# A change to a kernel

A Trainium2 kernel in raw Bass. Each change is traced through the code before it is run; then its result is given, and at the end why.

## The inputs

From the reference program:

~~~python
kernel_name = 'mk_gps_d2_gnn_r16_015d8a'
~~~

The reference program's inputs, by name, type and shape:

~~~text
x: float32 [6250, 256]
src: int32 [100000]
dst: int32 [100000]
edge_weight: float32 [100000]
L0_gnn_W1: float32 [256, 512]
L0_gnn_b1: float32 [512]
L0_gnn_W2: float32 [512, 256]
L0_gnn_b2: float32 [256]
L0_mix_Wq: float32 [256, 256]
L0_mix_Wk: float32 [256, 256]
L0_mix_Wv: float32 [256, 256]
L0_mix_Wm: float32 [256, 256]
L0_mix_W1: float32 [512, 512]
L0_mix_W2: float32 [512, 256]
L0_mix_g1: float32 [256]
L0_mix_b1: float32 [256]
L0_mix_g2: float32 [256]
L0_mix_b2: float32 [256]
L0_ffn_router_w: float32 [32, 256]
L0_ffn_router_b: float32 [32]
L0_ffn_W1: float32 [32, 256, 64]
L0_ffn_b1: float32 [32, 64]
L0_ffn_W2: float32 [32, 64, 256]
L0_ffn_b2: float32 [32, 256]
L1_gnn_weight: float32 [256, 256]
L1_mix_Wq: float32 [4, 256, 256]
L1_mix_Wk: float32 [4, 256, 256]
L1_mix_Wv: float32 [4, 256, 256]
L1_mix_Wo: float32 [4, 256, 256]
L1_mix_bo: float32 [4, 256]
L1_mix_ln1_g: float32 [4, 256]
L1_mix_ln1_b: float32 [4, 256]
L1_mix_W1: float32 [4, 256, 1024]
L1_mix_b1: float32 [4, 1024]
L1_mix_W2: float32 [4, 1024, 256]
L1_mix_b2: float32 [4, 256]
L1_mix_ln2_g: float32 [4, 256]
L1_mix_ln2_b: float32 [4, 256]
L1_ffn_router_w1: float32 [256, 128]
L1_ffn_router_b1: float32 [128]
L1_ffn_router_w2: float32 [128, 6]
L1_ffn_router_b2: float32 [6]
L1_ffn_expert_w1: float32 [6, 256, 256]
L1_ffn_expert_b1: float32 [6, 256]
L1_ffn_expert_w2: float32 [6, 256, 256]
L1_ffn_expert_b2: float32 [6, 256]
L1_ffn_expert_w3: float32 [6, 256, 256]
L1_ffn_expert_b3: float32 [6, 256]
~~~

## The kernel

This version passes the check below. Parts that the changes do not touch are left out, as marked.

~~~python
from contextlib import ExitStack
import concourse.bass as bass
from concourse import mybir
from concourse.alu_op_type import AluOpType as ALU
F32 = mybir.dt.float32
BF16 = mybir.dt.bfloat16
I32 = mybir.dt.int32
U32 = mybir.dt.uint32
ACT = mybir.ActivationFunctionType
AX = mybir.AxisListType
N, D, E = 6250, 256, 100000
T = 125
NT = N // T
# ... lines 14 to 20 stand in the diff
HEADS, DH = 8, 32
LAYERS = 4
# ... lines 23 to 26 left out
SCALE = DH ** -0.25
LOWEST = -3.0e38
# ... lines 29 to 36 stand in the diff
    return [">" + x for x in names]
KINDS = {
# ... lines 39 to 81 left out
class Stages:
    def __init__(self, sem, engine):
        self.sem, self.base, self.names, self.ahead = sem, {}, {}, {}
        self.phase, self.next, self.begun = None, 0, 0
        at = 0
# ... lines 87 to 93 left out
    def done(self, phase, stage, i, s=1):
        names, early = self.names[phase], self.ahead[phase]
        if stage in early:
            if first(i):
                return self.sem, self.base[phase] + 2 * early.index(stage) + s + 1
            i = i - 1
        at = self.base[phase] + 2 * len(early) + 2 * names.index(stage) + s + 1
        return self.sem, i * (2 * len(names)) + at
    def add(self, phase, stage, slots, s=None):
# ... lines 103 to 106 left out
        if self.begun < 2 * len(early):
            assert early[self.begun // 2] == stage, stage
            self.begun += n
            return self.sem, n
# ... lines 111 to 121 left out
        return self.sem, n + skipped
    def all(self, phase):
        return self.sem, self.base[phase]
class Transfers:
    def __init__(self, sems, phases):
        self.sems, self.phases = sems, phases
    def done(self, phase, i, s):
        before = self.phases.index(phase) * (NP - s)
        return self.sems[s], 16 * i + 16 * (before + 1)
# ... lines 131 to 153 left out
def pairs_ahead(engine, load, store):
# ... lines 155 to 157 left out
    with engine.Fori(1, NP - 2) as i:
# ... lines 159 to 163 left out
def first(i):
    return isinstance(i, int) and i == 0
def build(nc, a, out):
    ctx = ExitStack()
    with ctx:
        def sb(name, shape, dt=F32):
            return ctx.enter_context(nc.sbuf_tensor("sb_" + name, shape, dt))
        def sem(name):
            return ctx.enter_context(nc.semaphore(name))
        def dram(name, shape, dt=F32):
            return nc.dram_tensor("scratch_" + name, shape, dt).ap()
# ... lines 175 to 181 stand in the diff
        agg_all = sb("AGG", [128, NT * (D + 1)])
        XM = xm_all[0:T, :].rearrange("p (t n) -> p t n", n=D)
        AGG = agg_all[0:T, :].rearrange("p (t n) -> p t n", n=D + 1)
        work = {n: sb("work_" + n, [128, 2, 512]) for n in ("XC", "ZT", "QT", "KT", "TM", "FT", "QF")}
        VT = sb("VT", [T, 2, 2, 2, 129])
        HT = sb("HT", [128, 2, 8, CH])
        W0 = sb("W0", [128, 2048])
        W1 = sb("W1", [128, 4096])
        rows = sb("rows", [128, RING, D + 1])
# ... lines 191 to 204 stand in the diff
        MM = sb("MM", [128, 2, D])
        rowA, rowB = sb("rowA", [T, D]), sb("rowB", [T, D])
        rowR, rowS = sb("rowR", [T, NEXP]), sb("rowS", [T, NEXP1])
        STAT, MV = sb("STAT", [T, 2, 2, 6]), sb("MV", [T, 2, 2, 2])
        RV, RY, RT = (sb(n, [T, 2, 2]) for n in ("RV", "RY", "RT"))
        DN = sb("DN", [T, 2, 16])
        KM = sb("KM", [128, 2, 2])
        NM, NEG, AL, RUN = (sb(n, [128, 2]) for n in ("NM", "NEG", "AL", "RUN"))
        LG, OH = sb("LG", [T, 2, 2, NEXP]), sb("OH", [T, 2, 2, NEXP])
        MX, IXF = sb("MX", [T, 2, 2, 8]), sb("IXF", [T, 2, 2, 8])
        IX = sb("IX", [T, 2, 2, 8], U32)
        LM, GD, GA, GB = (sb(n, [T, 2, 2]) for n in ("LM", "GD", "GA", "GB"))
        DG, DY, DT = (sb(n, [T, NT]) for n in ("DG", "DY", "DT"))
        zero = sb("zero", [T, 1])
        grT, gendT = sb("grT", [NT, 1]), sb("gendT", [NT, 1])
# ... lines 220 to 223 left out
        col_at, at = {}, 0
        for name, source in vectors.items():
# ... lines 226 to 230 left out
        cols = sb("cols", [128, at])
# ... lines 232 to 247 left out
        bank = [ctx.enter_context(nc.psum_tensor(f"bank{n}", [128, 512], F32)) for n in range(8)]
        PA, PB, PC = ([bank[3 * s + n] for s in range(2)] for n in range(3))
        PSUMS = bank[6:8]
# ... lines 251 to 254 left out
        def part(region, at, k, n):
            return region[:, at:at + k * n].rearrange("p (k n) -> p k n", k=k)
# ... lines 257 to 259 left out
        w0_gnn1, w0_gnn2 = part(W0, 0, 2, 512), part(W0, 1024, 4, D)
        w1_gnn = part(W0, 0, 2, D)
        w0_m, w0_mix1, w0_mix2 = part(W1, 0, 2, D), part(W1, 512, 4, 512), part(W1, 2560, 4, D)
        w1_up, w1_down = part(W1, 0, 2, 1024), part(W1, 2048, 8, D)
        w0_up, w0_down = part(agg_all, 0, 2, NEXP * HEXP), part(agg_all, 4096, 16, D)
# ... lines 265 to 269 left out
        bexp0 = W1[0:NEXP, 2048:2048 + D]
        bexp1 = W1[0:NEXP1, 0:D]
        GT = W1[0:8, 256:256 + 2 * CH].rearrange("p (s n) -> p s n", s=2)
        P8, G1, G2 = (W1[0:T, at:at + 32].rearrange("p (s t e) -> p s t e", s=2, t=2) for at in (768, 800, 832))
        vector_rows, router_rows = HT[0:n_cols, 1, 0, 0:128], HT[0:NEXP, 1, 2:4, 0:128]
        w0_router = sb("w0_router", [128, 2, NEXP])
        w1_exp = [[part(W1, 1024 + 512 * (2 * m + e), 2, D) if e < 2 else part(agg_all, 512 * (NEXP1 * m + e), 2, D)
# ... lines 277 to 292 stand in the diff
        def transfers(name, phases):
            return Transfers([sem(f"{name}_{s}") for s in range(2)], phases)
# ... lines 295 to 304 left out
        weights_loaded = {p: sem("weights_" + p.replace(".", "_")) for p in PHASES}
        weights_loaded["rest"] = sem("weights_rest")
        weight_loads = {}
        consts_loaded = sem("consts_loaded")
        consts_made = sem("consts_made")
        consts_turned = sem("consts_turned")
        edges_loaded = sem("edges_loaded")
        blanked = sem("blanked")
        context_step = sem("context_step")
        sort_step = sem("sort_step")
# ... lines 315 to 322 stand in the diff
        onehot_made = sem("onehot_made")
        group_added = sem("group_added")
        agg_zeroed = sem("agg_zeroed")
        degree_step = sem("degree_step")
        def wait(engine, mark):
            engine.wait_ge(*mark)
        def hold(engine):
            engine.nop(nofuse=True)
# ... lines 331 to 337 left out
                        wait(engine, mark)
        CONTEXTS = ["A0"] + [f"A1.{n}" for n in range(LAYERS)]
# ... lines 340 to 350 stand in the diff
            def load(phase, *moves):
                for dst, source in moves:
                    sp.dma_start(dst, source).then_inc(weights_loaded[phase], 16)
# ... lines 354 to 363 stand in the diff
                if len(v.shape) == 2:
                    v = v.rearrange("l n -> (l n)")
# ... lines 366 to 372 left out
            def load_a0(i, slots):
                for s in slots:
                    if not first(i):
                        wait(sp, dve_done.done("A0", "z", i - 1, s))
                    sp.dma_start(XC[s], tiles(a["x"])[:, bass.ds(4 * i + 2 * s, 2), :])\
# ... lines 378 to 397 left out
            def load_b0(i, slots):
                for s in slots:
                    if not first(i):
                        wait(sp, pe_done.done("B0", "qT", i - 1, s))
                    sp.dma_start(QT[s], tiles(q0_d)[:, bass.ds(4 * i + 2 * s, 2), :])\
                        .then_inc(q_loaded.sems[s], 16)
                for s in slots:
                    if not first(i):
                        wait(sp, pe_done.done("B0", "h1", i - 1, s))
                    sp.dma_start(FT[s], xT_d[bass.ds(2 * i + s, 1), :, :].rearrange("u p (k n) -> p (u k) n", k=2))\
                        .then_inc(f_loaded.sems[s], 16)
                for s in slots:
                    if not first(i):
                        wait(sp, dve_done.done("B0", "r", i - 1, s))
                    sp.dma_start(ZT[s], tiles(xn0_d)[:, bass.ds(4 * i + 2 * s, 2), :])\
                        .then_inc(z_loaded.sems[s], 16)
                    sp.dma_start(XC[s], tiles(a["x"])[:, bass.ds(4 * i + 2 * s, 2), :])\
                        .then_inc(x_loaded.sems[s], 16)
            def store_b0(i, slots):
                for s in slots:
                    wait(sp, dve_done.done("B0", "r", i, s))
# ... lines 419 to 430 stand in the diff
            def load_c0a(i, slots):
                for s in slots:
                    if not first(i):
                        wait(sp, dve_done.done("C0a", "h", i - 1, s))
                    sp.dma_start(ZT[s], tiles(xn0_d)[:, bass.ds(4 * i + 2 * s, 2), :])\
                        .then_inc(z_loaded.sems[s], 16)
                for s in slots:
                    if not first(i):
                        wait(sp, dve_done.done("C0a", "x1", i - 1, s))
                    sp.dma_start(XC[s], tiles(r_d)[:, bass.ds(4 * i + 2 * s, 2), :])\
# ... lines 441 to 447 left out
            sp.dma_start(pos1_again, pos1_d).then_inc(unspilled, 16)
            sp.dma_start(rec1_again, rec1_d).then_inc(unspilled, 16)
# ... lines 450 to 517 left out
        def _(pool):
# ... lines 519 to 533 left out
            made(nc.gpsimd.memset(srec[:], 0.0))
            pool.wait_ge(consts_made, 8)
            made(nc.gpsimd.memset(srec[:, :, 1:2], -1.0))
            pool.wait_ge(consts_made, 9)
            for e in range(2):
                pool.dma_start(sorted_d[e].rearrange("(p t) c -> p t c", p=128), srec[:]).then_inc(blanked, 16)
            made(nc.gpsimd.iota(iota_t[:], pattern=[[1, T]], base=0, channel_multiplier=0,
                                allow_small_or_imprecise_dtypes=True))
            made(nc.gpsimd.iota(iota32[:], pattern=[[1, NEXP]], base=0, channel_multiplier=0,
# ... lines 543 to 546 left out
            pool.wait_ge(consts_made, 14)
            for h in range(4):
# ... lines 549 to 604 stand in the diff
                wait(pool, mark)
            gather(0, xn0_d)
# ... lines 607 to 618 left out
        def _(act):
            def move(dst, source, func=ACT.Copy, **k):
                return nc.scalar.activation(dst, source, func, **k)
            act.wait_ge(consts_turned, 1)
            move(cols[:], PC[0][:, 0:n_cols]).then_inc(consts_turned, 1)
# ... lines 624 to 681 left out
            def copy_turned(i, slots):
                for s in slots:
# ... lines 684 to 686 left out
                    move(QF[s], pfeat(PSUMS[s])).then_inc(*act_done.add("C0b", "zT", slots, s))
# ... lines 688 to 767 left out
            def body_c1b(i, slots):
# ... lines 769 to 775 left out
                def layer(e, m):
                    P, name = (PB, PC)[m], "ab"[m]
# ... lines 778 to 800 left out
        def _(dve):
# ... lines 802 to 811 left out
            def norm(phase, i, slots, source, pre="", ready=None):
# ... lines 813 to 822 left out
                for s in slots:
                    self_wait(phase, pre + "stats", i, s)
                    for t in range(2):
                        if t == 0:
                            hold(dve)
# ... lines 828 to 836 left out
            def normed(s, dst, x, t):
                return nc.vector.tensor_scalar(dst[:, t, :], x[:, t, :], MV[:, s, t, 0:1], RY[:, s, t:t + 1],
# ... lines 839 to 847 stand in the diff
                count = [count]
                def step(ins):
                    ins.then_inc(sort_step, 1)
                    count[0] += 1
                    dve.wait_ge(sort_step, count[0])
                return step
            def sort_prepare(e):
                key, other = ((src_i, dst_i), (dst_i, src_i))[e]
# ... lines 856 to 866 stand in the diff
                else:
# ... lines 868 to 897 stand in the diff
                step(nc.vector.tensor_tensor_scan(gend, gr, tmp[:, 0:NT], 0.0, ALU.add, ALU.add))
                step(nc.vector.tensor_tensor(base, gend, gr, ALU.subtract))
# ... lines 900 to 940 stand in the diff
            def begin_a0(i, slots):
                norm("A0", i, slots, lambda s: XC[s], ready=lambda s: wait(dve, x_loaded.done("A0", i, s)))
# ... lines 943 to 947 left out
                    normed(s, ZT[s], XC[s], 1).then_inc(*dve_done.add("A0", "z", slots, s))
# ... lines 949 to 955 stand in the diff
                        .then_inc(*dve_done.add("A0", "kmin", slots, s))
# ... lines 957 to 962 left out
                for name, x, P in (("k", KT, PB), ("q", QT, PA)):
                    for s in slots:
                        wait(dve, act_done.done("A0", name + "exp", i, s))
                        nc.vector.scalar_tensor_tensor(x[s], ptok(P[s]), 0.0, x[s], ALU.max, ALU.add)\
                            .then_inc(*dve_done.add("A0", name, slots, s))
                for s in slots:
# ... lines 969 to 971 left out
                    elif not first(i):
# ... lines 973 to 979 stand in the diff
                if phase == "A0":
                    for k in range(2):
                        ins = nc.vector.tensor_scalar(KD[:, k, :], ident[:], CTX[:, k, 128:129], None, ALU.mult)
                    ins.then_inc(context_step, 1)
                    for k in range(2):
                        ins = nc.vector.scalar_tensor_tensor(CN[:, k, :], CTX[:, k, 0:128], float(N), blocks[:],
                                                             ALU.mult, ALU.mult)
                else:
                    nc.vector.reciprocal(KR[:], CTX[:, :, 128:129]).then_inc(context_step, 1)
                    wait(dve, context(phase, "scaled"))
                    for k in range(2):
                        ins = nc.vector.scalar_tensor_tensor(CN[:, k, :], CTX[:, k, 0:128], KR[:, k, :], blocks[:],
                                                             ALU.mult, ALU.mult)
                ins.then_inc(context_step, 1)
                wait(dve, context(phase, "ready"))
                nc.vector.memset(RUN[:], LOWEST)
# ... lines 996 to 1001 stand in the diff
            nc.vector.tensor_tensor(rowB[:], rowB[:], rowC, ALU.add).then_inc(degree_step, 1)
            dve.wait_ge(degree_step, 1)
            def begin_b0(i, slots):
                for s in slots:
# ... lines 1006 to 1008 left out
                    nc.vector.tensor_tensor(TM[s], QT[s], both(KSB), ALU.mult)\
# ... lines 1010 to 1021 left out
                for s in slots:
                    self_wait("B0", "denrec", i, s)
                    nc.vector.tensor_tensor(heads(QT[s]), heads(QT[s]), per_head(s), ALU.mult)\
                        .then_inc(*dve_done.add("B0", "q", slots, s))
            def body_b0(i, slots, after):
                norm("B0", i, slots, lambda s: ptok(PB[s]), ready=lambda s: wait(dve, pe_done.done("B0", "msg", i, s)))
                for s in slots:
                    normed(s, TM[s], ptok(PB[s]), 0)
# ... lines 1030 to 1036 stand in the diff
                    if not first(i):
                        wait(dve, k_stored.done("B0", i - 1, s))
                    nc.vector.tensor_tensor(KT[s], ZT[s], XC[s], ALU.add)\
                        .then_inc(*dve_done.add("B0", "ox", slots, s))
                for s in slots:
# ... lines 1042 to 1048 stand in the diff
                    normed(s, TM[s], ptok(PA[s]), 0)
                    normed(s, TM[s], ptok(PA[s]), 1).then_inc(*dve_done.add("B0", "oz", slots, s))
                for s in slots:
                    self_wait("B0", "oz", i, s)
                    nc.vector.tensor_tensor(TM[s], TM[s], both(rowA[:]), ALU.mult)\
                        .then_inc(*dve_done.add("B0", "og", slots, s))
                for s in slots:
                    self_wait("B0", "og", i, s)
# ... lines 1057 to 1064 stand in the diff
            def one_hots(e, turn, u0, u1):
                for u in range(u0, u1):
                    dve.wait_ge(row_free, turn * RING + (e * NS + u + 1))
                    at = turn * RING + u
                    nc.vector.tensor_scalar(onehot[:, u, :], iota_t[:],
                                            srec[:, bass.ds(at, 1), 1:2].rearrange("p t u -> p (t u)"),
                                            srec[:, bass.ds(at, 1), 2:3].rearrange("p t u -> p (t u)"),
                                            ALU.is_equal, ALU.mult).then_inc(onehot_made, 1)
            def add_groups(e, turn, g0, g1):
                for g in range(g0, g1):
                    b = dve.value_load(gblk[0:1, e, bass.ds(turn * GROUPS + g, 1)], min_val=0, max_val=NT - 1)
                    dve.wait_ge(row_free, turn * RING + (e * NS + RING + 2 * g + 2))
                    dve.wait_ge(group_added, turn * GROUPS + (e * NG + 2 + g))
                    sums = AGG[:, bass.ds(b, 1), :]
                    nc.vector.tensor_tensor(sums, sums, PSUMS[g % 2][0:T, 0:D + 1].rearrange("p (u n) -> p u n", u=1),
# ... lines 1080 to 1088 left out
            def sum_edges(e):
# ... lines 1090 to 1096 left out
                dve.wait_ge(group_added, (e + 1) * NG + 2)
# ... lines 1098 to 1186 left out
            for n in range(LAYERS):
# ... lines 1188 to 1194 left out
                def body_a1(i, slots, after, phase=f"A1.{n}", begin=begin_a1):
# ... lines 1196 to 1240 left out
                    for k in range(2):
                        ins = nc.vector.scalar_tensor_tensor(CTX[:, k, :], CTX[:, k, :], AL[:, k:k + 1],
                                                             PC[0][:, 256 * k:256 * k + 129], ALU.mult, ALU.add)
# ... lines 1244 to 1249 left out
                pairs_next(dve, begin_a1, body_a1)
                self_wait(f"A1.{n}", "ctx", NP - 1)
# ... lines 1252 to 1259 stand in the diff
                        wait(dve, pe_done.done(phase, "att", i, s))
                        nc.vector.tensor_tensor(state(i, s), state(i, s), ptok(PB[s]), ALU.add)\
# ... lines 1262 to 1266 left out
                    norm(phase, i, slots, lambda s: state(i, s),
                         ready=lambda s: (self_wait(phase, "bo", i, s), hold(dve)))
# ... lines 1269 to 1273 left out
                def body_b1(i, slots, after, phase=f"B1.{n}", begin=begin_b1):
                    if phase == "B1.0":
                        n_tiles = 2 * len(slots)
                        nc.vector.tensor_copy(AGG[:, bass.ds(4 * i, n_tiles), :],
                                              zero[:].rearrange("p (t n) -> p t n", t=1)
                                              .to_broadcast([T, n_tiles, D + 1])).then_inc(agg_zeroed, 1)
# ... lines 1280 to 1296 left out
            dve.wait_ge(group_added, 2 * NG + 2)
            enter(dve, "C1a")
            count = [1]
            def mark(k, ins):
                ins.then_inc(degree_step, 1)
                count[0] += 1
                dve.wait_ge(degree_step, count[0])
# ... lines 1304 to 1396 left out
        def _(pe):
# ... lines 1398 to 1403 left out
            def tokens(dst, source, w, k0=0, k1=2, begin=True, end=True):
                for k in range(k0, k1):
                    for t in range(2):
                        ins = nc.tensor.matmul(dst[:, t, :], source[:, k, T * t:T * t + T], w[:, k, :],
# ... lines 1408 to 1410 left out
            def hidden(dst, w, b0, sources):
                for b in range(2):
                    n = 0
                    for source, k0 in sources:
                        for k in range(2):
                            ins = nc.tensor.matmul(dst[:, b, :], w[:, k0 + k, 128 * (b0 + b):128 * (b0 + b) + 128],
                                                   source[:, k, :], start=(n == 0), stop=(n == 2 * len(sources) - 1))
# ... lines 1418 to 1433 stand in the diff
                for u in range(2 * g0, 2 * g1):
                    pe.wait_ge(gathered[u], turn * 16 + (16 * (e * NS // RING + 1)))
                    pe.wait_ge(onehot_made, turn * RING + (e * NS + u + 1))
                    if u % 2 == 0:
                        pe.wait_ge(group_added, turn * GROUPS + (e * NG + u // 2 + 1))
                    nc.tensor.matmul(PSUMS[u // 2 % 2][0:T, 0:D + 1], onehot[:, u, :], rows[:, u, :],
                                     start=(u % 2 == 0), stop=(u % 2 == 1)).then_inc(row_free, 1)
# ... lines 1441 to 1444 left out
            def sum_edges(e):
                with pe.Fori(0, NS // RING) as i:
# ... lines 1447 to 1537 left out
            def body_c0a(i, slots):
# ... lines 1539 to 1543 left out
                for h, P in enumerate((PB, PC)):
                    for s in slots:
# ... lines 1546 to 1549 left out
                        hidden(pfeat(P[s]), w0_gnn1, 2 * h, ((FT[s], 0),)).then_inc(*pe_done.add("C0a", f"h{h}", slots, s))
# ... lines 1551 to 1555 left out
            def turn_z(i, slots):
                for s in slots:
# ... lines 1558 to 1560 left out
                    turn_tok(pfeat(PSUMS[s]), ZB[s]).then_inc(*pe_done.add("C0b", "zT", slots, s))
# ... lines 1562 to 1582 left out
            def body_c0b(i, slots, after):
                def up(p):
                    for s in slots:
# ... lines 1586 to 1592 left out
                        P = pfeat((PB, PC)[p % 2][s])
# ... lines 1594 to 1800 left out
~~~

## The check

Each version is built for the chip and then run in the instruction-level simulator with its race detector on. The run must end, and the outputs must be finite and agree with the reference within bounds. A version can fail by a data race, a semaphore race, a deadlock, NaN or inf, wrong values, a read of memory that it has not written, or a refusal by the build. The simulator fills memory that was never written with NaN and refuses most reads of bytes that still belong to an earlier tile.

## Change 1, to the kernel above

~~~diff
--- before.py
+++ after.py
@@ -14,7 +14,11 @@
 CH = 2 * T
 NC = N // CH
 NP = (NC + 1) // 2
-EC = E // T
+P = 128
+EM = E // P
+EC = EM + 1
+LAST = E - P * EM
+FIRST_COLUMNS = 96
 GR = 256
 NG = (E + NT * (GR - 1)) // GR
 NS = 2 * NG
@@ -29,8 +33,9 @@
 ROUND = 12582912.0
 GUESS = 0x5F3759DF
 MASKED = 1e30
+SECOND = 1024.0
 RING = 8
-assert T * EC == E and NC % 2 == 1 and NS % (2 * RING) == 0 and EC % (2 * RING) == 0
+assert 0 < LAST <= P and NC % 2 == 1 and NS % RING == 0
 RSQRT = ["var", "bits", "half", "guess"] + [f"newton{n}{x}" for n in range(3) for x in "abc"]
 LN = ["stats", "mean"] + RSQRT
 def ahead(*names):
@@ -175,7 +180,7 @@
         xn0_d, r_d, x2_d, xn1_d, q0_d = (dram(n, [N, D]) for n in ("xn0", "r", "x2", "xn1", "q0"))
         xT_d, qT_d = (dram(n, [NC, 128, 2 * CH]) for n in ("xT", "qT"))
         sorted_d = [dram(f"sorted{e}", [128 * NS, 3]) for e in range(2)]
-        rec1_d, pos1_d = dram("rec1", [T, EC * 3]), dram("pos1", [T, EC], U32)
+        rec1_d, pos1_d = dram("rec1", [P, EC * 3]), dram("pos1", [P, EC], U32)
         def tiles(x):
             return x.rearrange("(t p) n -> p t n", p=T)
         xm_all = sb("XM", [128, NT * D])
@@ -191,14 +196,12 @@
         onehot = work["TM"][:, :, :].rearrange("p s n -> p (s n)")[:, 0:RING * T].rearrange("p (u n) -> p u n", n=T)
         srec = sb("srec", [128, NS, 3])
         gblk = sb("gblk", [1, 2, NG], I32)
-        ring_idx = sb("ring_idx", [128, 2, RING], U32)
-        ring_rec = sb("ring_rec", [T, 2, RING * 3])
         ident = sb("ident", [128, 128])
         ones = sb("ones", [128, 128])
         lower = sb("lower", [128, 128])
         blocks = sb("blocks", [128, 128])
         iota_t = sb("iota_t", [128, T])
-        iota_b = sb("iota_b", [T, NT])
+        iota_b = sb("iota_b", [P, NT])
         iota32 = sb("iota32", [T, NEXP])
         CTX = sb("CTX", [128, 2, 129])
         KR = sb("KR", [128, 2, 1])
@@ -277,16 +280,18 @@
                    for e in range(NEXP1)] for m in range(3)]
         w1_rh, w1_router = part(W0, 512, 2, 128), part(W0, 768, 1, NEXP1)
         def xs(n, w=1):
-            return xm_all[0:T, n * EC:(n + w) * EC]
+            return xm_all[:, n * EC:(n + w) * EC]
         src_i, dst_i, ew = xs(0).bitcast(I32), xs(1).bitcast(I32), xs(2)
         pos = [xs(3).bitcast(U32), xs(7).bitcast(U32)]
         rec = [xs(4, 3), xs(8, 3)]
-        keyf, blk, is_b, scan, rank, start, lane, tmp = (agg_all[0:T, n * EC:(n + 1) * EC] for n in range(8))
+        keyf, blk, is_b, scan, rank, start, lane, tmp = (agg_all[:, n * EC:(n + 1) * EC] for n in range(8))
+        half, odd, step_of = keyf, lane, start
         iota_g = agg_all[0:NT, 8 * EC:8 * EC + NG]
         gcmp = agg_all[0:NT, 8 * EC + NG:8 * EC + 2 * NG]
-        tot, gr, gend, base = (agg_all[0:T, n:n + NT] for n in range(8 * EC + 2 * NG, 8 * EC + 2 * NG + 4 * NT, NT))
-        pos1_again = agg_all[0:T, 8192:8192 + EC].bitcast(U32)
-        rec1_again = agg_all[0:T, 8192 + EC:8192 + 4 * EC]
+        tot, gr, gend, base, packed = (agg_all[:, n:n + NT]
+                                       for n in range(8 * EC + 2 * NG, 8 * EC + 2 * NG + 5 * NT, NT))
+        pos1_again = agg_all[:, 8192:8192 + EC].bitcast(U32)
+        rec1_again = agg_all[:, 8192 + EC:8192 + 4 * EC]
         pe_done = Stages(sem("psum_filled"), "pe")
         act_done = Stages(sem("act_stage_done"), "act")
         dve_done = Stages(sem("dve_stage_done"), "dve")
@@ -315,8 +320,8 @@
         sort_sums = sem("sort_sums")
         spilled = sem("spilled")
         unspilled = sem("unspilled")
-        ring_copied = sem("ring_copied")
-        scattered = [sem(f"scattered_{h}") for h in range(2)]
+        edges_padded = sem("edges_padded")
+        scattered = [sem(f"scattered_{e}") for e in range(2)]
         srec_loaded = sem("srec_loaded")
         gathered = [sem(f"gathered_{q}") for q in range(RING)]
         row_free = sem("row_free")
@@ -340,11 +345,17 @@
         CONTEXT_STEPS = ["scaled", "masked", "turned", "turned_out", "times_w", "ready", "cleared"]
         def context(phase, step):
             return context_step, len(CONTEXT_STEPS) * CONTEXTS.index(phase) + CONTEXT_STEPS.index(step) + 1
-        RANKED = 8
-        COUNTED = RANKED + 4 * NT
-        GROUPED = COUNTED + 8
-        STARTED = GROUPED + 2 * NT
-        SORT_STEPS = STARTED + 9
+        PREPARED = 12
+        RANKED = PREPARED + 2 * NT
+        COUNTED = RANKED + 3
+        DECODED = COUNTED + 6
+        GROUPED = DECODED + 8
+        PLACE = 2 * NT + 6
+        CHUNKS = ((slice(0, FIRST_COLUMNS), slice(FIRST_COLUMNS, EC)), (slice(0, EC),))
+        SORT_BASE = (0, GROUPED + 2 * PLACE + 3)
+        SORT_END = SORT_BASE[1] + GROUPED + PLACE + 3
+        def placed(e, n):
+            return SORT_BASE[e] + GROUPED + PLACE * n
         block = ctx.enter_context(nc.Block())
         @block.sync
         def _(sp):
@@ -354,10 +365,13 @@
                 weight_loads[phase] = 16 * len(moves)
             def row(v):
                 return v.rearrange("(u n) -> u n", u=1).to_broadcast([T, v.shape[0]])
-            def spread(x):
-                return x.rearrange("(p c) -> p c", p=T)
-            for dst, source in ((src_i, a["src"]), (dst_i, a["dst"]), (ew, a["edge_weight"])):
-                sp.dma_start(dst, spread(source)).then_inc(edges_loaded, 16)
+            edges = ((src_i, a["src"]), (dst_i, a["dst"]), (ew, a["edge_weight"]))
+            for dst, source in edges:
+                sp.dma_start(dst[:, 0:EM], source[0:P * EM].rearrange("(p c) -> p c", p=P)).then_inc(edges_loaded, 16)
+            sp.wait_ge(edges_padded, 3)
+            for dst, source in edges:
+                sp.dma_start(dst[0:LAST, EM:EC], source[P * EM:E].rearrange("(p c) -> p c", c=1))\
+                    .then_inc(edges_loaded, 16)
             load("A0", (wk, byk(a["L0_mix_Wk"])), (wv, byk(a["L0_mix_Wv"])), (wq, byk(a["L0_mix_Wq"])))
             for name, source in vectors.items():
                 v = a[source]
@@ -419,12 +433,11 @@
                     sp.dma_start(tiles(r_d)[:, bass.ds(4 * i + 2 * s, 2), :], KT[s])\
                         .then_inc(k_stored.sems[s], 16)
             pairs_ahead(sp, load_b0, store_b0)
-            wait(sp, (sort_step, 2 * SORT_STEPS))
+            sp.wait_ge(sort_step, placed(1, 1))
             sp.dma_start(rec1_d, rec[1]).then_inc(spilled, 16)
             sp.dma_start(pos1_d, pos[1]).then_inc(spilled, 16)
             def load_sorted(e):
-                for h in range(2):
-                    wait(sp, (scattered[h], (e + 1) * 16 * EC // 2))
+                sp.wait_ge(scattered[e], 16 * EC)
                 sp.dma_start(srec[:], sorted_d[e].rearrange("(p t) c -> p t c", p=128)).then_inc(srec_loaded, 16)
             load_sorted(0)
             enter(sp, "C0a")
@@ -549,56 +562,30 @@
                 made(nc.gpsimd.memset(blocks[32 * h:32 * h + 32, 32 * h:32 * h + 32], 1.0))
             pool.wait_ge(consts_made, 18)
             nc.gpsimd.memset(rows[:, :, D:D + 1], 1.0).then_inc(row_free, RING)
-            copies = [0]
             def scatter(e):
                 pool.wait_ge(blanked, 32)
-                if e == 0:
-                    pool.wait_ge(sort_step, SORT_STEPS)
-                    p_all, r_all = pos[0], rec[0]
-                else:
+                if e:
                     pool.wait_ge(unspilled, 32)
-                    p_all, r_all = pos1_again, rec1_again
-                c0 = copies[0]
-                def both_halves(i):
-                    for h in range(2):
-                        at = i * (2 * RING) + h * RING
-                        if e or not first(i):
-                            pool.wait_ge(scattered[h], i * (16 * RING) + e * 16 * EC // 2)
-                        nc.gpsimd.tensor_copy(ring_idx[0:T, h, :], p_all[:, bass.ds(at, RING)])\
-                            .then_inc(ring_copied, 1)
-                        nc.gpsimd.tensor_copy(ring_rec[:, h, :], r_all[:, bass.ds(3 * at, 3 * RING)])\
-                            .then_inc(ring_copied, 1)
-                        settled(i * 4 + (c0 + 2 * h + 2))
-                        for q in range(RING):
-                            nc.gpsimd.indirect_dma_start(
-                                out=sorted_d[e], out_offset=bass.IndirectOffsetOnAxis(
-                                    ap=ring_idx[0:T, h, q:q + 1], axis=0),
-                                in_=ring_rec[:, h, 3 * q:3 * q + 3], in_offset=None).then_inc(scattered[h], 16)
-                both_halves(0)
-                with pool.Fori(1, EC // (2 * RING)) as i:
-                    both_halves(i)
-                copies[0] += 4 * (EC // (2 * RING))
-            def settled(count):
-                pool.wait_ge(ring_copied, count)
-                hold(pool)
+                p_all, r_all = (pos[0], rec[0]) if e == 0 else (pos1_again, rec1_again)
+                for c in range(EC):
+                    for n, chunk in enumerate(CHUNKS[0]):
+                        if e == 0 and c == chunk.start:
+                            pool.wait_ge(sort_step, placed(0, n + 1))
+                            hold(pool)
+                    n = P if c < EM else LAST
+                    nc.gpsimd.indirect_dma_start(
+                        out=sorted_d[e], out_offset=bass.IndirectOffsetOnAxis(ap=p_all[0:n, c:c + 1], axis=0),
+                        in_=r_all[0:n, 3 * c:3 * c + 3], in_offset=None).then_inc(scattered[e], 16)
             def gather(e, table):
                 pool.wait_ge(srec_loaded, 16 * (e + 1))
-                c0 = copies[0]
-                with pool.Fori(0, NS // (2 * RING)) as i:
-                    for h in range(2):
-                        at = i * (2 * RING) + h * RING
-                        nc.gpsimd.tensor_copy(ring_idx[:, h, :],
-                                              srec[:, bass.ds(at, RING), 0:1].bitcast(U32)
-                                              .rearrange("p t u -> p (t u)")).then_inc(ring_copied, 1)
-                        settled(i * 2 + (c0 + h + 1))
-                        for q in range(RING):
-                            pool.wait_ge(row_free, at + (e * NS + q + 1))
-                            hold(pool)
-                            nc.gpsimd.indirect_dma_start(
-                                out=rows[:, q, 0:D], out_offset=None, in_=table,
-                                in_offset=bass.IndirectOffsetOnAxis(ap=ring_idx[:, h, q:q + 1], axis=0))\
-                                .then_inc(gathered[q], 16)
-                copies[0] += 2 * (NS // (2 * RING))
+                hold(pool)
+                for t in range(NS):
+                    pool.wait_ge(row_free, e * NS + t + 1)
+                    hold(pool)
+                    nc.gpsimd.indirect_dma_start(
+                        out=rows[:, t % RING, 0:D], out_offset=None, in_=table,
+                        in_offset=bass.IndirectOffsetOnAxis(
+                            ap=srec[:, t, 0:1].bitcast(U32), axis=0)).then_inc(gathered[t % RING], 16)
             scatter(0)
             wait_all = z_stored.all("B0")
             for mark in wait_all:
@@ -839,9 +826,11 @@
                                                ALU.subtract, ALU.mult)
             def state(i, s):
                 return XM[:, bass.ds(4 * i + 2 * s, 2), :]
-            dve.wait_ge(edges_loaded, 48)
+            for x, pad in ((src_i, -1), (dst_i, -1), (ew, 0.0)):
+                nc.vector.memset(x[:, EM:EC], pad).then_inc(edges_padded, 1)
+            dve.wait_ge(edges_loaded, 96)
             sums_at, sums_of_groups = PSUMS
-            TOT, BEFORE, TOTT = sums_at[0:T, 0:NT], sums_at[0:T, 64:64 + NT], sums_at[0:NT, 128:129]
+            TOT, BEFORE, TOTT = sums_at[:, 0:NT], sums_at[:, 64:64 + NT], sums_at[0:NT, 128:129]
             GENDT, TILE_OF = sums_of_groups[0:NT, 0:1], sums_of_groups[0:1, 8:8 + NG]
             to_groups = (1.0 / GR, (GR - 1) / (2.0 * GR))
             def steps(count):
@@ -856,11 +845,15 @@
                 fields = rec[e].rearrange("p (c f) -> p c f", f=3)
                 def field(n):
                     return fields[:, :, n:n + 1].rearrange("p c u -> p (c u)")
-                step = steps(e * SORT_STEPS)
+                step = steps(SORT_BASE[e])
                 step(nc.vector.tensor_copy(keyf, key))
                 step(nc.vector.tensor_scalar(blk, keyf, float((T - 1) / 2), 1.0 / T, ALU.subtract, ALU.mult))
                 step(nc.vector.tensor_scalar(blk, blk, ROUND, ROUND, ALU.add, ALU.subtract))
                 step(nc.vector.scalar_tensor_tensor(field(1), blk, float(-T), keyf, ALU.mult, ALU.add))
+                step(nc.vector.tensor_scalar(half, blk, 0.5, 0.5, ALU.subtract, ALU.mult))
+                step(nc.vector.tensor_scalar(half, half, ROUND, ROUND, ALU.add, ALU.subtract))
+                step(nc.vector.scalar_tensor_tensor(odd, half, -2.0, blk, ALU.mult, ALU.add))
+                step(nc.vector.tensor_scalar(step_of, odd, SECOND - 1.0, 1.0, ALU.mult, ALU.add))
                 step(nc.vector.tensor_copy(field(0).bitcast(I32), other))
                 if e == 0:
                     step(nc.vector.tensor_copy(field(2), ew))
@@ -868,30 +861,36 @@
                     step(nc.vector.memset(field(2), 1.0))
                 step(nc.vector.memset(rank, 0.0))
                 step(nc.vector.memset(tmp, 0.0))
-            is_b2, scan2 = lane, start
             def sort_rank(e, k):
-                before = e * SORT_STEPS + RANKED
-                def compare(buffer, j, over):
-                    dve.wait_ge(sort_step, k * 8 + (before - over))
-                    nc.vector.tensor_scalar(buffer, blk, iota_b[:, bass.ds(2 * k + j, 1)], None, ALU.is_equal)\
-                        .then_inc(sort_step, 1)
-                def place(buffer, found, j, over):
-                    nc.vector.tensor_copy(tot[:, bass.ds(2 * k + j, 1)], found[:, EC - 1:EC]).then_inc(sort_step, 1)
-                    dve.wait_ge(sort_step, k * 8 + (before + over))
-                    hold(dve)
-                    nc.vector.copy_predicated(rank, buffer.bitcast(I32), found).then_inc(sort_step, 1)
-                compare(is_b, 0, 2)
-                compare(is_b2, 1, 0)
-                for j, (buffer, found) in enumerate(((is_b, scan), (is_b2, scan2))):
-                    dve.wait_ge(sort_step, k * 8 + (before + j + 1))
-                    nc.vector.tensor_tensor_scan(found, buffer, tmp, 0.0, ALU.add, ALU.add).then_inc(sort_step, 1)
-                dve.wait_ge(sort_step, k * 8 + (before + 3))
-                place(is_b, scan, 0, 3)
-                dve.wait_ge(sort_step, k * 8 + (before + 4))
-                place(is_b2, scan2, 1, 6)
+                before = SORT_BASE[e] + PREPARED
+                dve.wait_ge(sort_step, k * 4 + before)
+                nc.vector.scalar_tensor_tensor(is_b, half, iota_b[:, bass.ds(k, 1)], step_of, ALU.is_equal, ALU.mult)\
+                    .then_inc(sort_step, 1)
+                dve.wait_ge(sort_step, k * 4 + (before + 1))
+                nc.vector.tensor_tensor_scan(scan, is_b, tmp, 0.0, ALU.add, ALU.add).then_inc(sort_step, 1)
+                dve.wait_ge(sort_step, k * 4 + (before + 2))
+                nc.vector.tensor_copy(packed[:, bass.ds(k, 1)], scan[:, EC - 1:EC]).then_inc(sort_step, 1)
+                hold(dve)
+                nc.vector.copy_predicated(rank, is_b.bitcast(I32), scan).then_inc(sort_step, 1)
+            def sort_decode(e):
+                dve.wait_ge(sort_step, SORT_BASE[e] + RANKED)
+                step = steps(SORT_BASE[e] + RANKED)
+                pairs_of = tot.rearrange("p (k u) -> p k u", u=2)
+                first_of, second_of = (pairs_of[:, :, u:u + 1].rearrange("p k u -> p (k u)") for u in range(2))
+                both_of = packed[:, 0:NT // 2]
+                high = (SECOND / 2 - 0.5, 1.0 / SECOND)
+                step(nc.vector.tensor_scalar(second_of, both_of, *high, ALU.subtract, ALU.mult))
+                step(nc.vector.tensor_scalar(second_of, second_of, ROUND, ROUND, ALU.add, ALU.subtract))
+                step(nc.vector.scalar_tensor_tensor(first_of, second_of, -SECOND, both_of, ALU.mult, ALU.add))
+                step(nc.vector.tensor_scalar(is_b, rank, *high, ALU.subtract, ALU.mult))
+                step(nc.vector.tensor_scalar(is_b, is_b, ROUND, ROUND, ALU.add, ALU.subtract))
+                step(nc.vector.scalar_tensor_tensor(rank, is_b, -SECOND, rank, ALU.mult, ALU.add))
+                step(nc.vector.tensor_tensor(is_b, is_b, rank, ALU.subtract))
+                step(nc.vector.tensor_tensor(is_b, is_b, odd, ALU.mult))
+                step(nc.vector.tensor_tensor(rank, rank, is_b, ALU.add))
             def sort_groups(e):
                 dve.wait_ge(sort_sums, 3 * e + 1)
-                step = steps(e * SORT_STEPS + COUNTED)
+                step = steps(SORT_BASE[e] + DECODED)
                 step(nc.vector.memset(start, 0.0))
                 step(nc.vector.tensor_scalar(gr, TOT, *to_groups, ALU.mult, ALU.add))
                 step(nc.vector.tensor_scalar(gr, gr, ROUND, ROUND, ALU.add, ALU.subtract))
@@ -900,41 +899,53 @@
                 step(nc.vector.scalar_tensor_tensor(base, base, float(GR), BEFORE, ALU.mult, ALU.add))
                 step(nc.vector.tensor_scalar(grT[:], TOTT, *to_groups, ALU.mult, ALU.add))
                 step(nc.vector.tensor_scalar(grT[:], grT[:], ROUND, ROUND, ALU.add, ALU.subtract))
-            def sort_start(e, k):
-                before = e * SORT_STEPS + GROUPED
+            is_b2 = lane
+            def sort_start(e, n, k):
+                cols, before = CHUNKS[e][n], placed(e, n)
                 for j, buffer in enumerate((is_b, is_b2)):
                     dve.wait_ge(sort_step, k * 4 + (before + j - 1))
-                    nc.vector.tensor_scalar(buffer, blk, iota_b[:, bass.ds(2 * k + j, 1)],
+                    nc.vector.tensor_scalar(buffer[:, cols], blk[:, cols], iota_b[:, bass.ds(2 * k + j, 1)],
                                             base[:, bass.ds(2 * k + j, 1)], ALU.is_equal, ALU.mult)\
                         .then_inc(sort_step, 1)
                 for j, buffer in enumerate((is_b, is_b2)):
                     dve.wait_ge(sort_step, k * 4 + (before + 2 * j + 1))
-                    nc.vector.tensor_tensor(start, start, buffer, ALU.add).then_inc(sort_step, 1)
-            def sort_finish(e):
-                dve.wait_ge(sort_step, e * SORT_STEPS + STARTED)
-                step = steps(e * SORT_STEPS + STARTED)
-                step(nc.vector.scalar_tensor_tensor(start, start, -1.0, rank, ALU.add, ALU.add))
-                step(nc.vector.tensor_scalar(lane, start, 63.5, 1.0 / 128, ALU.subtract, ALU.mult))
-                step(nc.vector.tensor_scalar(lane, lane, ROUND, ROUND, ALU.add, ALU.subtract))
-                step(nc.vector.scalar_tensor_tensor(start, lane, -128.0, start, ALU.mult, ALU.add))
-                step(nc.vector.scalar_tensor_tensor(start, start, float(NS), lane, ALU.mult, ALU.add))
-                step(nc.vector.tensor_copy(pos[e], start))
+                    nc.vector.tensor_tensor(start[:, cols], start[:, cols], buffer[:, cols], ALU.add)\
+                        .then_inc(sort_step, 1)
+            def sort_place(e, n):
+                begun = placed(e, n) + 2 * NT
+                dve.wait_ge(sort_step, begun)
+                step = steps(begun)
+                at, of, slot = (x[:, CHUNKS[e][n]] for x in (start, rank, lane))
+                step(nc.vector.scalar_tensor_tensor(at, at, -1.0, of, ALU.add, ALU.add))
+                step(nc.vector.tensor_scalar(slot, at, 63.5, 1.0 / 128, ALU.subtract, ALU.mult))
+                step(nc.vector.tensor_scalar(slot, slot, ROUND, ROUND, ALU.add, ALU.subtract))
+                step(nc.vector.scalar_tensor_tensor(at, slot, -128.0, at, ALU.mult, ALU.add))
+                step(nc.vector.scalar_tensor_tensor(at, at, float(NS), slot, ALU.mult, ALU.add))
+                step(nc.vector.tensor_copy(pos[e][:, CHUNKS[e][n]], at))
+            def sort_blocks(e):
+                step = steps(placed(e, len(CHUNKS[e])))
                 dve.wait_ge(sort_sums, 3 * e + 2)
                 step(nc.vector.tensor_tensor(gendT[:], GENDT, grT[:], ALU.add))
                 step(nc.vector.tensor_scalar(gcmp, iota_g, gendT[:], None, ALU.is_ge))
                 dve.wait_ge(sort_sums, 3 * e + 3)
                 step(nc.vector.tensor_scalar(gblk[:, e, :], TILE_OF, float(NT - 1), None, ALU.min))
-            def sort_beside(part, i, half):
-                if not (isinstance(i, int) and 4 * i + 2 * half >= NT):
-                    part(1, i * 2 + half)
+            def rank_beside(i, h):
+                if not (isinstance(i, int) and 4 * i + 2 * h >= NT):
+                    sort_rank(1, i * 2 + h)
+            def start_beside(i, h):
+                if not (isinstance(i, int) and 4 * i + 2 * h >= NT):
+                    sort_start(1, 0, i * 2 + h)
             dve.wait_ge(consts_made, 7)
             sort_prepare(0)
             with dve.Fori(0, NT // 2) as k:
                 sort_rank(0, k)
+            sort_decode(0)
             sort_groups(0)
-            with dve.Fori(0, NT // 2) as k:
-                sort_start(0, k)
-            sort_finish(0)
+            for n in range(len(CHUNKS[0])):
+                with dve.Fori(0, NT // 2) as k:
+                    sort_start(0, n, k)
+                sort_place(0, n)
+            sort_blocks(0)
             sort_prepare(1)
             dve.wait_ge(consts_loaded, 16 * (len(vectors) + 3))
             dve.wait_ge(consts_made, 18)
@@ -949,7 +960,7 @@
             def body_a0(i, slots, after):
                 if after:
                     begin_a0(i + 1, after)
-                sort_beside(sort_rank, i, 0)
+                rank_beside(i, 0)
                 for s in slots:
                     wait(dve, pe_done.done("A0", "k", i, s))
                     nc.vector.tensor_scalar(KT[s], ptok(PB[s]), 0.0, None, ALU.min)\
@@ -973,7 +984,7 @@
                         self_wait("A0", "ctx", i - 1, 1)
                     nc.vector.tensor_tensor(CTX[:], CTX[:], PB[s][:, :].rearrange("p (k n) -> p k n", k=2)[:, :, 0:129],
                                             ALU.add).then_inc(*dve_done.add("A0", "ctx", slots, s))
-                sort_beside(sort_rank, i, 1)
+                rank_beside(i, 1)
             pairs_next(dve, begin_a0, body_a0)
             self_wait("A0", "ctx", NP - 1)
             def make_context(phase):
@@ -996,6 +1007,7 @@
                 nc.vector.memset(CTX[:], 0.0).then_inc(context_step, 1)
                 wait(dve, context(phase, "cleared"))
             make_context("A0")
+            sort_decode(1)
             sort_groups(1)
             enter(dve, "B0")
             dve.wait_ge(weights_loaded["B0"], weight_loads["B0"])
@@ -1030,7 +1042,7 @@
                     normed(s, TM[s], ptok(PB[s]), 1).then_inc(*dve_done.add("B0", "m", slots, s))
                 if after:
                     begin_b0(i + 1, after)
-                sort_beside(sort_start, i, 0)
+                start_beside(i, 0)
                 for s in slots:
                     wait(dve, z_loaded.done("B0", i, s))
                     wait(dve, x_loaded.done("B0", i, s))
@@ -1042,7 +1054,7 @@
                     self_wait("B0", "ox", i, s)
                     nc.vector.tensor_tensor(KT[s], KT[s], both(rowB[:]), ALU.add)\
                         .then_inc(*dve_done.add("B0", "or", slots, s))
-                sort_beside(sort_start, i, 1)
+                start_beside(i, 1)
                 norm("B0", i, slots, lambda s: ptok(PA[s]), "o",
                      ready=lambda s: wait(dve, pe_done.done("B0", "out", i, s)))
                 for s in slots:
@@ -1057,8 +1069,9 @@
                     nc.vector.tensor_tensor(KT[s], KT[s], TM[s], ALU.add)\
                         .then_inc(*dve_done.add("B0", "r", slots, s))
             pairs_next(dve, begin_b0, body_b0)
-            sort_finish(1)
-            dve.wait_ge(sort_step, 2 * SORT_STEPS)
+            sort_place(1, 0)
+            sort_blocks(1)
+            dve.wait_ge(sort_step, SORT_END)
             nc.vector.memset(zero[:], 0.0)
             nc.vector.memset(agg_all[0:T, :], 0.0).then_inc(agg_zeroed, 1)
             dve.wait_ge(agg_zeroed, 1)
@@ -1252,8 +1265,7 @@
                 make_context(f"A1.{n}")
                 enter(dve, f"B1.{n}")
                 if n == 0:
-                    for h in range(2):
-                        dve.wait_ge(scattered[h], 16 * EC)
+                    dve.wait_ge(scattered[1], 16 * EC)
                 dve.wait_ge(weights_loaded[f"B1.{n}"], weight_loads[f"B1.{n}"])
                 def begin_b1(i, slots, phase=f"B1.{n}"):
                     for s in slots:
@@ -1418,16 +1430,16 @@
                             n += 1
                 return ins
             def sort_counts(e):
-                pe.wait_ge(sort_step, e * SORT_STEPS + COUNTED)
-                nc.tensor.matmul(PSUMS[0][0:T, 0:NT], ones[0:T, 0:T], tot, start=True, stop=True)
-                nc.tensor.matmul(PSUMS[0][0:T, 64:64 + NT], lower[0:T, 0:T], tot, start=True, stop=True)
-                nc.tensor.matmul(PSUMS[0][0:NT, 128:129], tot, ones[0:T, 0:1], start=True, stop=True)\
+                pe.wait_ge(sort_step, SORT_BASE[e] + COUNTED)
+                nc.tensor.matmul(PSUMS[0][:, 0:NT], ones[:], tot, start=True, stop=True)
+                nc.tensor.matmul(PSUMS[0][:, 64:64 + NT], lower[:], tot, start=True, stop=True)
+                nc.tensor.matmul(PSUMS[0][0:NT, 128:129], tot, ones[:, 0:1], start=True, stop=True)\
                     .then_inc(sort_sums, 1)
-                pe.wait_ge(sort_step, e * SORT_STEPS + GROUPED)
+                pe.wait_ge(sort_step, SORT_BASE[e] + GROUPED)
                 nc.tensor.matmul(PSUMS[1][0:NT, 0:1], lower[0:NT, 0:NT], grT[:], start=True, stop=True)\
                     .then_inc(sort_sums, 1)
             def sort_tiles(e):
-                pe.wait_ge(sort_step, (e + 1) * SORT_STEPS - 1)
+                pe.wait_ge(sort_step, placed(e, len(CHUNKS[e])) + 2)
                 nc.tensor.matmul(PSUMS[1][0:1, 8:8 + NG], ones[0:NT, 0:1], gcmp, start=True, stop=True)\
                     .then_inc(sort_sums, 1)
             def sum_groups(e, turn, g0, g1):
~~~

### Trace

1. The hunks in order.
   - Constants: P=128, EM=781, EC=782, LAST=32, FIRST_COLUMNS=96, SECOND=1024.
   - rec1_d and pos1_d get 128 rows. ring_idx and ring_rec go. iota_b gets 128 rows.
   - Sort views in xm_all and agg_all take all partitions. `half`, `odd`, `step_of` alias keyf, lane, start. `packed` is new.
   - Semaphores: edges_padded is new, ring_copied goes, scattered is per e. The sort_step bases are rewritten.
   - SP: edge loads in two parts, new waits for spill and load_sorted.
   - Pool: scatter and gather unrolled, with offsets taken directly from pos and srec.
   - DVE: pad memsets, packed ranks, decode, chunked start and place.
   - DVE in B1.0 waits on scattered[1]. PE counts use 128 partitions.

2. Sizes. 128*781 = 99968, so LAST = 32. NG = 112750//256 = 440 and NS = 880 = 8*110. The xs views end at 11*782 = 8602, below 12800. In agg_all, iota_g starts at 6256, gcmp at 6696, tot at 7136, and packed ends at 7386. pos1_again and rec1_again span 8192 to 11320, below 12850. All fit.

3. Does the tail column race with its padding? The first DMAs write columns 0..780 and the memsets write column 781. SP has `sp.wait_ge(edges_padded, 3)` before writing `dst[0:LAST, EM:EC]`. DVE waits for 6*16 = 96 before reading. Memset, DMA and read are chained, so every cell of the 128 by 782 keys is written.

4. What do padded keys give? Key -1: blk = round(-63/125) = -1, half = round(-0.75) = -1, odd = 1. half never equals k in 0..24, so these cells are not counted. rank stays 0 and start stays 0. The place value is -1, lane is -1, at is 127, and pos is 127*880-1, which is nonnegative. Column 781 is scattered only for partitions 0..31, so a padded record never leaves that way.

5. Step numbers. sort_prepare has keyf, blk, blk, field1, half, half, odd, step_of, field0, field2, rank, tmp: 12 = PREPARED. Ranking adds 25*4 = 100, so RANKED = 112. Decode has 9 steps, tot being final after 3: COUNTED = 115, DECODED = 121. sort_groups has 8: GROUPED = 129. A chunk has 100+6 = 106 = PLACE. sort_blocks has 3. SORT_BASE[1] = 129+212+3 = 344 and SORT_END = 344+129+106+3 = 582. The counts agree.

6. sort_rank by hand. At k=0 the wait is base+12, then is_b gives 13. The wait for 13 precedes the scan, which gives 14. The wait for 14 precedes both the packed copy (15) and copy_predicated (16). At k=1 the wait is 16, so is_b and scan are free. k=24 ends at 112. Both readers of scan start after its completion, and is_b is rewritten only after all four.

7. Is the packing exact? A scan is at most 782*1024 = 800768, below 2^24. The first count is at most 782. (1024s+f-511.5)/1024 lies from s-0.4995 to s+0.264, so rounding gives s. The rank becomes first + odd*(second-first). lane still holds odd until decode ends. step_of is overwritten by the start memset in sort_groups, after its last use.

8. sort_start. Chunk 0 waits 128, 129 at k=0, then 130 and 132 for the adds. The 132 wait covers is_b2 and the first add. Chunk 1 starts at 235; its first wait is 234, which the placement steps have already passed. start was zeroed in all columns. Each chunk writes only its own columns of pos. Beside A0 and B0, i=12, h=0 gives k=24 and h=1 gives 4*12+2 = 50, which is skipped: 25 turns.

9. PE operands. tot is 128 by 50 and `ones[:]`, `lower[:]` are 128 by 128. The lines filling lower's full extent are left out. Outputs at 0:50, 64:114 and 128:129 lie in one bank. Each is one start/stop matmul, so cleared flags lose nothing; the Trainium skill's PSUM page says first_mm clears bits, not data. DVE reads after sort_sums.

10. Can scatter(0) run into DVE? Pool issues column 0 after sort_step 235, when pos columns 0..95 are complete, and column 96 after 341. rec[0] is complete at step 10. DVE writes columns 96.. meanwhile, which is disjoint. Each DMA adds 16 and 782 give 12512, exactly what load_sorted waits for; only the total is waited on. The DMA page of the Trainium skill says the full count is the landing signal, and 16*EC is the full count of all DMAs on that semaphore.

11. scatter(1) waits unspilled 32 and then issues with no hold, unlike the others. The wait still stands ahead on Pool's queue, and the printed lines show no ordering role for the nop that a wait lacks. The SP spill waits placed(1,1) = 344+235 = 579, the last pos[1] copy.

12. gather. t=0..7 need row_free 1..8, supplied by the memset's RING. t=8 needs 9, i.e. the matmul of row 0. t=879 needs 880. For e=1, t=0 needs 881, meaning 873 matmuls, which frees slot 0. gathered[t % 8] has one DMA in flight, since row_free depends on the earlier matmul.

13. srec is now read by the gather DMAs. Can load_sorted(1) overwrite it early? The write waits scattered[1]; scatter(1) follows the reload into agg_all. gathered leads to the matmuls, group_added and the DVE sums that must finish before AGG is released. The SP waits around lines 441 to 447 are left out, but the reload shares AGG columns in the former code too. Pool's own order places gather(0) before scatter(1). rec[0] in XM is likewise safe through scattered[0].

14. Does -1 in field 0 matter? `field(0).bitcast(I32)` stores 0xFFFFFFFF, a NaN pattern when seen as fp32. scatter(0) avoids those rows. `sp.dma_start(rec1_d, rec[1])` moves partitions 32..127 of column 781 as F32, and the reload moves them back. No arithmetic reads them and no scatter selects them. A finite check applied to plain copies would object, but nothing printed shows one, so this stays the main residual doubt.

15. Weighing. Counts, aliases, rounding and row reuse close. The riskiest new access is the gather's direct read of srec, closed by the scattered[1] wait behind unspilled. The fp32 spill of padded integer bits is a possible objection as NaN, not an established one. The forecast is a pass.

Verdict before the run: it passes the check (chance of passing: 66 in 100).

### Result

The version produced NaN or inf.

~~~text
NonfiniteError: sb_XM has 96 nan elements, 0.0319693094629156%
~~~

## Trying a fix

Step 14 names it: the 96 NaN elements in sb_XM are field 0 of rec[1], column 781, partitions 32 to 127, padded -1; 0.03197% matches 128*3*782 spilled elements. A repair can be an integer pad, finite as F32, that still matches no block.

~~~diff
--- before.py
+++ after.py
@@ -827,5 +827,5 @@
             def state(i, s):
                 return XM[:, bass.ds(4 * i + 2 * s, 2), :]
-            for x, pad in ((src_i, -1), (dst_i, -1), (ew, 0.0)):
+            for x, pad in ((src_i, N), (dst_i, N), (ew, 0.0)):
                 nc.vector.memset(x[:, EM:EC], pad).then_inc(edges_padded, 1)
             dve.wait_ge(edges_loaded, 96)
~~~

Key 6250 gives blk 50 (49.504 rounded), half 25 (24.75 rounded), odd 0. `half` is compared with 0 to 24 and blk with 0 to 49, so nothing is counted and pos stays 111759. As F32 the integer is a finite subnormal. Counts and space are unchanged. The remaining risk lies later, now reached: `scatter(1)` without a hold, and reuse of srec behind left-out waits. These weigh less than the closed fault. Chance of passing: 81 in 100.

The patched version passed the check.

The run confirms that a pad of 6250 passes the whole check; the patched version was not run on a chip. The patch only quiets the check: by the code the outputs do not depend on the pad, and the padded cells are still neither counted nor scattered. Only unused values change, such as field 1 there, from 124 to 0. Nothing of the change is given up. The two risks named in the forecast drew no failure.

## Why change 1 failed

The check's list has NaN or inf as a failure of its own, and the message shows it applied to an SBUF tensor that an instruction accesses, although no arithmetic uses the words. That the access is `sp.dma_start(rec1_d, rec[1])` is likely; the message names no instruction. Before the change `assert T * EC == E` left no padding, so field 0 held only real node indices, whose bits are finite as F32. By the code these words do no harm on a chip: the spill is a copy without a cast, and the scatters stop at `n = P if c < EM else LAST`.

The trace in hindsight. Step 14 went wrong. It had the whole mechanism and then let the case go because "nothing printed shows one", meaning a finite check on plain copies. The stated check lists NaN or inf beside the demand for finite outputs and does not exempt plain copies. That no arithmetic reads the words bears on harm to a chip, not on this check. Counting 128 − 32 = 96 such words was possible before the run.

Step 15 repeated the error by calling the spill "a possible objection as NaN, not an established one". Step 4 tested the pad as a key and as a position, where its arithmetic holds, but not as a payload. The recounted step numbers, waits and buffer extents in steps 2, 5, 6 and 8 agree with the code.

To carry over. When padding integers are stored through a bitcast into an F32 buffer, read the pad's bit pattern as fp32 and find every F32-typed access that covers it, plain DMA copies included; an int32 -1 is a NaN pattern there, and this check refuses it even where the words are only copied.
